# A change to a kernel

A Trainium2 kernel in raw Bass. Each change is traced through the code before it is run; then its result is given, and at the end why.

## The inputs

The reference program's inputs, by name, type and shape:

~~~text
x: float32 [8, 128, 512]
ctx_4096: float32 [8, 128, 512]
pos_BxS2: int32 [8, 128]
mask_BxSxS2_ik0: int32 [8, 128, 128]
g_xattn: float32 [1]
g_ffn: float32 [1]
L0_xattn_Wq: float32 [512, 4096]
L0_xattn_Wk: float32 [512, 1024]
L0_xattn_Wv: float32 [512, 1024]
L0_xattn_Wo: float32 [4096, 512]
L0_ffn_w12: float32 [1024, 512]
L0_ffn_b12: float32 [1024]
L0_ffn_w3: float32 [512, 512]
L0_ffn_b3: float32 [512]
~~~

## The kernel

This version passes the check below.

~~~python
import concourse.bass as bass
import numpy as np
from concourse import mybir
from contextlib import ExitStack
F32 = mybir.dt.float32
F32R = mybir.dt.float32r
I32 = mybir.dt.int32
ALU = mybir.AluOpType
ACT = mybir.ActivationFunctionType
B, S, E = 8, 128, 512
H, KVH, D = 32, 8, 128
GH = H // KVH
KT = E // 128
TOK = B * S
HB = B // 2
HT = HB * S
M = 512
MAX_POS, THETA = 512, 10000.0
EPS = 1e-5
SCORE_SCALE = -1.0 / float(np.sqrt(np.float32(D)))
MASKED = float(2.0 ** 100)
NEWTON = 3
NEWTON_OPS = 2 + 3 * NEWTON
UNITS = 2 * KVH
BLOCKS = 6 * UNITS
AHEAD = 7
PAIRS = 2 * UNITS
RAW = 5
W_FIRST, W_GROUP = 6, 10
def rope_table():
    inv_freq = (1.0 / THETA ** (np.arange(0, D, 2, dtype=np.float32) / np.float32(D))).astype(np.float32)
    angle = np.arange(MAX_POS, dtype=np.float32)[:, None] * inv_freq[None, :]
    c, s = np.cos(angle), np.sin(angle)
    return np.ascontiguousarray(np.concatenate([c, c, s, -s], axis=1).astype(np.float32))
def block_of(f):
    return f % 6
def ropes_until(u2, j):
    return 5 * u2 + (1 if j == 0 else j)
def build(nc, x, ctx, pos, mask, g_x, g_f, Wq, Wk, Wv, Wo, w12, b12, w3, b3, out):
    table = nc.inline_tensor(rope_table(), "rope_table")
    table = table.ap() if hasattr(table, "ap") else table
    es = ExitStack()
    base = (nc.sbuf_base + 31) // 32 * 32
    at = {"top": base}
    def place(name, shape, dt, offset=None):
        size = int(np.prod(shape[1:])) * 4
        if offset is None:
            offset = at["top"]
            at["top"] += (size + 31) // 32 * 32
        at[name] = offset
        return nc.alloc_sbuf_tensor_at(name, shape, dt, offset=offset)
    def sem(name):
        return es.enter_context(nc.semaphore(name))
    with es:
        xT_hi, xT_lo = place("xT_hi", [128, KT, TOK], F32R), place("xT_lo", [128, KT, TOK], F32R)
        cT_hi, cT_lo = place("cT_hi", [128, KT, TOK], F32R), place("cT_lo", [128, KT, TOK], F32R)
        resid = place("resid", [128, B, E], F32)
        wq_hi, wq_lo = place("wq_hi", [128, GH, KT * 128], F32R), place("wq_lo", [128, GH, KT * 128], F32R)
        wk_hi, wk_lo = place("wk_hi", [128, KT * 128], F32R), place("wk_lo", [128, KT * 128], F32R)
        wv_hi, wv_lo = place("wv_hi", [128, KT * 128], F32R), place("wv_lo", [128, KT * 128], F32R)
        wo_hi, wo_lo = place("wo_hi", [128, GH, E], F32R), place("wo_lo", [128, GH, E], F32R)
        raw = place("raw", [128, RAW, 512], F32)
        cosT, sinT = place("cosT", [128, TOK], F32), place("sinT", [128, TOK], F32)
        mfill = place("mfill", [128, B, S], F32)
        q32 = place("q32", [128, 2, GH, HT], F32)
        q_hi, q_lo = place("q_hi", [128, 2, GH, S], F32R), place("q_lo", [128, 2, GH, S], F32R)
        k_parts = place("k_parts", [128, 2, HB, 2 * S], F32R)
        v_hi, v_lo = place("v_hi", [128, 2, HB, D], F32R), place("v_lo", [128, 2, HB, D], F32R)
        k32, v32 = place("k32", [128, HT], F32), place("v32", [128, HT], F32)
        t_cos, t_sin = place("t_cos", [128, 2, HT], F32), place("t_sin", [128, 2, HT], F32)
        prob = place("prob", [128, 2, GH, S], F32)
        pT_hi, pT_lo = place("pT_hi", [128, 2, GH, S], F32R), place("pT_lo", [128, 2, GH, S], F32R)
        o_hi, o_lo = place("o_hi", [128, 2, GH, S], F32R), place("o_lo", [128, 2, GH, S], F32R)
        xnorm = place("xnorm", [128, 2, E], F32, at["prob"])
        ident = place("ident", [128, 128], F32)
        small = place("small", [128, 128], F32)
        ctx_raw = place("ctx_raw", [128, B, E], F32, at["q32"])
        rope_tok = place("rope_tok", [128, B, 256], F32, at["pT_hi"])
        mask_raw = place("mask_raw", [128, B, S], I32, at["o_hi"])
        ffn_raw = place("ffn_raw", [128, 4, 512], F32, at["wk_hi"])
        ffn_raw2 = place("ffn_raw2", [128, 4, 512], F32, at["q32"])
        xnorm2 = place("xnorm2", [128, 4, E], F32, at["cosT"])
        act1_hi = place("act1_hi", [128, 4, HT], F32R, at["q32"])
        act1_lo = place("act1_lo", [128, 4, HT], F32R, at["q32"] + 4 * HT * 4)
        b3_row = place("b3_row", [128, E], F32, at["k32"])
        pos_raw = place("pos_raw", [128, B], I32)
        pos_fix = place("pos_fix", [128, B], I32)
        b12_col = place("b12_col", [128, 8], F32)
        def col(i, n=1):
            return small[:, i:i + n]
        nmin = [small[:, 0:4], small[:, 4:8]]
        psum_row = [small[:, 8:12], small[:, 12:16]]
        rrow = [small[:, 16:20], small[:, 20:24]]
        tg_x, tg_f = col(24), col(25)
        graw = col(26, 2)
        mv = small[:, 32:48].rearrange("p (b t) -> p b t", t=2)
        var = col(48, 8)
        rstd = col(56, 8)
        newton = col(80, 8)
        posf = col(64, 8)
        stats = small[:, 72:78]
        def bank(name, n=1):
            return es.enter_context(nc.psum_tensor(name, [128, 512 * n], F32))
        f_bank = [bank("f_bank0"), bank("f_bank1")]
        s_banks, t_bank, pv_bank = bank("s_banks", 2), bank("t_bank"), bank("pv_bank")
        o_bank = [bank("o_bank0"), bank("o_bank1")]
        s_parts = s_banks[:, :].rearrange("p (h two k) -> p h two k", h=GH, two=2)
        tile_bank = [s_banks[:, 0:512], s_banks[:, 512:1024], o_bank[0][:, :], o_bank[1][:, :]]
        up_bank = [s_banks[:, 0:512], s_banks[:, 512:1024], t_bank[:, :], pv_bank[:, :]]
        x_loaded = [sem(f"x_loaded{i}") for i in range(B)]
        ctx_loaded = [sem(f"ctx_loaded{i}") for i in range(B)]
        pos_loaded, mask_loaded, gate_loaded, bias_loaded = sem("pos_loaded"), sem("mask_loaded"), sem("gate_loaded"), sem("bias_loaded")
        rope_loaded = [sem(f"rope_loaded{i}") for i in range(B)]
        raw_loaded = [sem(f"raw_loaded{i}") for i in range(RAW)]
        ffn_loaded = [sem(f"ffn_loaded{i}") for i in range(7)]
        out_stored = sem("out_stored")
        ident_zero, ident_done = sem("ident_zero"), sem("ident_done")
        dve_small, act_small = sem("dve_small"), sem("act_small")
        dve_xn, pe_tile, act_tile, dve_tile = sem("dve_xn"), sem("pe_tile"), sem("act_tile"), sem("dve_tile")
        pe_block, pe_vT, pe_score, pe_pT, pe_pv, pe_out = (sem(n) for n in ("pe_block", "pe_vT", "pe_score", "pe_pT", "pe_pv", "pe_out"))
        dve_rot, pool_rope, act_khi, pool_klo = (sem(n) for n in ("dve_rot", "pool_rope", "act_khi", "pool_klo"))
        act_v32, act_vhi, dve_vlo = (sem(n) for n in ("act_v32", "act_vhi", "dve_vlo"))
        act_qhi, pool_qlo = sem("act_qhi"), sem("pool_qlo")
        dve_mask, act_exp, dve_recip, pool_norm = (sem(n) for n in ("dve_mask", "act_exp", "dve_recip", "pool_norm"))
        act_pThi, dve_pTlo, act_ohi, dve_olo, dve_acc = (sem(n) for n in ("act_pThi", "dve_pTlo", "act_ohi", "dve_olo", "dve_acc"))
        act_whi, pool_wlo = sem("act_whi"), sem("pool_wlo")
        pe_up, act_silu, dve_gate, act_ghi, dve_glo, pe_down, dve_out, dve_st, dve_b3, bias3_loaded, dve_masked = (sem(n) for n in (
            "pe_up", "act_silu", "dve_gate", "act_ghi", "dve_glo", "pe_down", "dve_out", "dve_st", "dve_b3", "bias3_loaded", "dve_masked"))
        dve_newton = sem("dve_newton")
        block = es.enter_context(nc.Block())
        def f32(ap):
            return ap.bitcast(F32)
        def last_unit(g, c):
            return isinstance(g, int) and 2 * g + c // 2 == UNITS - 1
        def chunk_src(kind, group):
            if kind == 0 or kind == 1:
                w = Wk if kind == 0 else Wv
                return w[:, bass.ds(group * D, D)].rearrange("(t p) c -> p t c", p=128)
            return Wq[:, bass.ds(group * (GH * D) + (kind - 2) * D, D)].rearrange("(t p) c -> p t c", p=128)
        def wo_src(group, h):
            return Wo[bass.ds(group * (GH * D) + h * D, D), :]
        def chunk_dst(kind):
            if kind == 0:
                return wk_hi[:, :], wk_lo[:, :]
            if kind == 1:
                return wv_hi[:, :], wv_lo[:, :]
            return wq_hi[:, kind - 2, :], wq_lo[:, kind - 2, :]
        def pair_chunks(g, c):
            r, G = c % 4, g + c // 4
            def chunk(off, dst, free):
                return W_GROUP * G + off + 1, off % RAW, 16 * (W_GROUP // RAW * G + off // RAW + 1), dst, free
            if r == 0:
                first = isinstance(G, int) and G == 0
                return [chunk(W_FIRST + h, (wo_hi[:, h, :], wo_lo[:, h, :]), None if first else (pe_out, 8 * G)) for h in range(GH)]
            if isinstance(G, int) and G == KVH - 1:
                return []
            return [chunk(W_GROUP + kind, chunk_dst(kind), (pe_block, 12 * G + 6 + kind + 1)) for kind in {1: [0, 1, 2], 2: [3, 4, 5], 3: []}[r]]
        def rope_slot(idx):
            return (ropes_until(idx // 6, idx % 6) - 1) % 2
        TILES = [("ctx", b) for b in range(4)] + [("rope", 0), ("rope", 1)] + [("x", b) for b in range(4)] + \
                [("ctx", b) for b in range(4, 8)] + [("x", b) for b in range(4, 8)] + [("rope", 2), ("rope", 3)]
        FFN_T = len(TILES)
        H_T = FFN_T + 12
        def tile_of(what, b):
            return TILES.index((what, b))
        def ffn_tile_src(t):
            if t < RAW:
                return raw[:, t, :], raw_loaded[t], 16 * ((W_FIRST + W_GROUP * KVH - 6 + t) // RAW + 1)
            if t < RAW + 4:
                return ffn_raw[:, t - RAW, :], ffn_loaded[t - RAW], 16
            return ffn_raw2[:, t - RAW - 4, :], ffn_loaded[t - RAW], 16
        @block.sync
        def _(sp):
            def rows(dst, src, b, s):
                sp.dma_start(dst[:, b, :], src[b]).then_inc(s[b], 16)
            def first_chunk(s):
                sp.dma_start(raw[:, s, :].rearrange("p (t c) -> p t c", t=KT), chunk_src(s, 0)).then_inc(raw_loaded[s], 16)
            for b in range(4):
                rows(ctx_raw, ctx, b, ctx_loaded)
            first_chunk(0)
            first_chunk(1)
            for b in range(4):
                rows(resid, x, b, x_loaded)
            for s in range(2, RAW):
                first_chunk(s)
            for b in range(4, 8):
                rows(ctx_raw, ctx, b, ctx_loaded)
            for b in range(4, 8):
                rows(resid, x, b, x_loaded)
            sp.dma_start(mask_raw[:, :, :], mask.rearrange("b q k -> q b k")).then_inc(mask_loaded, 16)
            def load_chunk(s, slot, src, parts):
                sp.wait_ge(act_whi, s - RAW + 1)
                sp.wait_ge(pool_wlo, s - RAW + 1)
                dst = raw[:, slot, :]
                if parts:
                    dst = dst.rearrange("p (t c) -> p t c", t=KT)
                sp.dma_start(dst, src).then_inc(raw_loaded[slot], 16)
            load_chunk(5, 0, chunk_src(5, 0), True)
            def group_loads(G, last):
                s0 = W_FIRST + W_GROUP * G
                for h in range(GH):
                    load_chunk(s0 + h, (W_FIRST + h) % RAW, wo_src(G, h), False)
                if not last:
                    for k in range(6):
                        load_chunk(s0 + 4 + k, (W_FIRST + 4 + k) % RAW, chunk_src(k, G + 1), True)
            with sp.Fori(0, KVH - 1) as G:
                group_loads(G, False)
            group_loads(KVH - 1, True)
            for t in range(12):
                dst, s, _ = ffn_tile_src(t)
                if t < RAW:
                    sp.wait_ge(act_whi, W_FIRST + W_GROUP * KVH - 6 + t - RAW + 1)
                    sp.wait_ge(pool_wlo, W_FIRST + W_GROUP * KVH - 6 + t - RAW + 1)
                elif t == RAW:
                    sp.wait_ge(pe_block, BLOCKS - 4)
                elif t == RAW + 4:
                    sp.wait_ge(act_qhi, 4 * (UNITS - 1))
                    sp.wait_ge(pool_qlo, 4 * (UNITS - 1))
                src = w12[t * 128:(t + 1) * 128, :] if t < 8 else w3[(t - 8) * 128:(t - 7) * 128, :]
                sp.dma_start(dst, src).then_inc(s, 16)
            sp.wait_ge(act_khi, UNITS)
            sp.wait_ge(pool_klo, UNITS)
            sp.dma_start(b3_row[:, :], b3.partition_broadcast(128)).then_inc(bias3_loaded, 16)
            for b in range(B):
                sp.wait_ge(dve_out, b + 1)
                sp.dma_start(out[b], resid[:, b, :]).then_inc(out_stored, 16)
            sp.wait_ge(out_stored, 16 * B)
        @block.tensor
        def _(pe):
            def three(dst, st, mv_, start, stop):
                nc.tensor.matmul(dst, st[0], mv_[0], start=start, stop=False)
                nc.tensor.matmul(dst, st[0], mv_[1], start=False, stop=False)
                return nc.tensor.matmul(dst, st[1], mv_[0], start=False, stop=stop)
            def transpose4(dst, src):
                for t in range(4):
                    mm = nc.tensor.transpose(dst[:, t * 128:(t + 1) * 128], src(t), ident[:, :])
                return mm
            def tile(what, b):
                t = tile_of(what, b)
                if t >= 4:
                    pe.wait_ge(act_tile, t - 3)
                    pe.wait_ge(dve_tile, t - 3)
                if what == "ctx":
                    pe.wait_ge(ctx_loaded[b], 16)
                    mm = transpose4(tile_bank[t % 4], lambda k: ctx_raw[:, b, k * 128:(k + 1) * 128])
                elif what == "x":
                    pe.wait_ge(dve_xn, b + 1)
                    mm = transpose4(tile_bank[t % 4], lambda k: xnorm[:, b % 2, k * 128:(k + 1) * 128])
                else:
                    pe.wait_ge(rope_loaded[2 * b], 16)
                    pe.wait_ge(rope_loaded[2 * b + 1], 16)
                    mm = transpose4(tile_bank[t % 4], lambda k: rope_tok[:, 2 * b + k % 2, (k // 2) * 128:(k // 2 + 1) * 128])
                mm.then_inc(pe_tile, 1)
            def tiles_done(t):
                pe.wait_ge(act_tile, t + 1)
                pe.wait_ge(dve_tile, t + 1)
            def project(kind, half, bank, wready):
                pe.wait_ge(act_whi, wready)
                pe.wait_ge(pool_wlo, wready)
                hi, lo = chunk_dst(kind)
                mh, ml = (cT_hi, cT_lo) if kind < 2 else (xT_hi, xT_lo)
                for k in range(KT):
                    w = slice(k * 128, (k + 1) * 128)
                    tk = slice(half * HT, (half + 1) * HT)
                    mm = three(bank[:, :], (hi[:, w], lo[:, w]), (mh[:, k, tk], ml[:, k, tk]), k == 0, k == KT - 1)
                mm.then_inc(pe_block, 1)
            def bank_free(g, idx):
                p = idx - 2
                u2, j = 2 * g + p // 6, p % 6
                if j == 1:
                    pe.wait_ge(act_v32, u2 + 1)
                else:
                    pe.wait_ge(dve_rot, ropes_until(u2, j))
            def first_block(f):
                if f >= 2:
                    bank_free(0, f)
                project(f % 6, f // 6, f_bank[f % 2], f % 6 + 1)
            pe.wait_ge(ident_done, 1)
            for b in range(4):
                tile("ctx", b)
            tiles_done(tile_of("ctx", 3))
            first_block(0)
            first_block(1)
            tile("rope", 0)
            tile("rope", 1)
            for b in range(4):
                tile("x", b)
            pe.wait_ge(act_v32, 1)
            transpose4(pv_bank, lambda b: v32[:, b * 128:(b + 1) * 128]).then_inc(pe_vT, 1)
            tiles_done(tile_of("x", 3))
            for f in range(2, 6):
                first_block(f)
            for b in range(4, 8):
                tile("ctx", b)
            tiles_done(tile_of("ctx", 7))
            first_block(6)
            for b in range(4, 8):
                tile("x", b)
            tile("rope", 2)
            tile("rope", 3)
            tiles_done(len(TILES) - 1)
            def block_slot(g, c, i):
                idx = AHEAD + 3 * c + i
                if isinstance(g, int) and 12 * g + idx >= BLOCKS:
                    return
                bank_free(g, idx)
                G = g + idx // 12
                project(idx % 6, (idx // 6) % 2, f_bank[idx % 2], W_GROUP * G + idx % 6 + 1)
            def scores(g, c, k):
                n, sl = 8 * g + 2 * c + k, k
                u2, b = 2 * g + c // 2, 2 * (c % 2) + k
                pe.wait_ge(act_qhi, n + 1)
                pe.wait_ge(pool_qlo, n + 1)
                if k == 0:
                    pe.wait_ge(act_khi, u2 + 1)
                    pe.wait_ge(pool_klo, u2 + 1)
                if not (isinstance(n, int) and n < 1):
                    pe.wait_ge(dve_masked, 2 * n)
                ks = (c // 2) % 2
                for h in range(GH):
                    nc.tensor.matmul(s_banks[:, 256 * h:256 * (h + 1)], q_hi[:, sl, h, :], k_parts[:, ks, b, :], start=True, stop=False)
                    mm = nc.tensor.matmul(s_banks[:, 256 * h:256 * h + 128], q_lo[:, sl, h, :], k_parts[:, ks, b, 0:128], start=False, stop=True)
                mm.then_inc(pe_score, 1)
            def prob_transpose(g, c, k):
                n = 8 * g + 2 * c + k
                pe.wait_ge(pool_norm, n + 1)
                pe.wait_ge(act_pThi, n)
                pe.wait_ge(dve_pTlo, n)
                transpose4(t_bank, lambda h: prob[:, k, h, :]).then_inc(pe_pT, 1)
            def pv(g, c, k):
                n = 8 * g + 2 * c + k
                u2, b = 2 * g + c // 2, 2 * (c % 2) + k
                pe.wait_ge(act_pThi, n + 1)
                pe.wait_ge(dve_pTlo, n + 1)
                done = u2 + 1 if last_unit(g, c) else u2 + 2
                pe.wait_ge(act_vhi, done)
                pe.wait_ge(dve_vlo, done)
                pe.wait_ge(act_ohi, n)
                pe.wait_ge(dve_olo, n)
                vs = (c // 2) % 2
                three(pv_bank[:, :], (v_hi[:, vs, b, :], v_lo[:, vs, b, :]),
                      (pT_hi[:, k].rearrange("p h s -> p (h s)"), pT_lo[:, k].rearrange("p h s -> p (h s)")), True, True).then_inc(pe_pv, 1)
            def out_proj(n, k, w_count):
                pe.wait_ge(act_ohi, n + 1)
                pe.wait_ge(dve_olo, n + 1)
                pe.wait_ge(act_whi, w_count)
                pe.wait_ge(pool_wlo, w_count)
                pe.wait_ge(dve_acc, n + 1)
                for h in range(GH):
                    mm = three(o_bank[k][:, :], (o_hi[:, k, h, :], o_lo[:, k, h, :]), (wo_hi[:, h, :], wo_lo[:, h, :]), h == 0, h == GH - 1)
                mm.then_inc(pe_out, 1)
            def pair(g, c):
                first = isinstance(g, int) and 4 * g + c == 0
                u_next = 2 * g + c // 2 + 1
                scores(g, c, 0)
                block_slot(g, c, 0)
                scores(g, c, 1)
                block_slot(g, c, 1)
                if c % 2 == 0:
                    if first:
                        pe.wait_ge(act_vhi, 1)
                        pe.wait_ge(dve_vlo, 1)
                    pe.wait_ge(act_v32, u_next + 1)
                    if not first:
                        pe.wait_ge(act_ohi, 8 * g + 2 * c)
                        pe.wait_ge(dve_olo, 8 * g + 2 * c)
                    transpose4(pv_bank, lambda b: v32[:, b * 128:(b + 1) * 128]).then_inc(pe_vT, 1)
                wcount = wo_count(g + (c - 1) // 4)
                prob_transpose(g, c, 0)
                if not first:
                    out_proj(8 * g + 2 * c - 2, 0, wcount)
                pv(g, c, 0)
                prob_transpose(g, c, 1)
                if not first:
                    out_proj(8 * g + 2 * c - 1, 1, wcount)
                pv(g, c, 1)
                block_slot(g, c, 2)
            def wo_count(G):
                return W_FIRST + W_GROUP * G + GH
            def last_pair(c):
                g, wcount = KVH - 1, wo_count(KVH - 1)
                tiles = iter(range(5 * c - 8, 5 * c - 3))
                scores(g, c, 0)
                out_proj(8 * g + 2 * c - 2, 0, wcount)
                scores(g, c, 1)
                out_proj(8 * g + 2 * c - 1, 1, wcount)
                ffn_tile(next(tiles))
                prob_transpose(g, c, 0)
                ffn_tile(next(tiles))
                ffn_tile(next(tiles))
                pv(g, c, 0)
                prob_transpose(g, c, 1)
                ffn_tile(next(tiles))
                ffn_tile(next(tiles))
                pv(g, c, 1)
            def ffn_tile(t):
                src, loaded, count = ffn_tile_src(t)
                pe.wait_ge(loaded, count)
                if t < 2:
                    bank_free(KVH - 1, 12 + t)
                else:
                    tiles_done(FFN_T + t - 2)
                transpose4(f_bank[t % 2], lambda k: src[:, k * 128:(k + 1) * 128]).then_inc(pe_tile, 1)
            pair(0, 0)
            with pe.Fori(0, KVH - 1) as g:
                for c in range(1, 5):
                    pair(g, c)
            pair(KVH - 1, 1)
            ffn_tile(0)
            ffn_tile(1)
            last_pair(2)
            last_pair(3)
            def h_tile(b):
                pe.wait_ge(dve_xn, B + b + 1)
                tiles_done(H_T + b - 2)
                transpose4(f_bank[b % 2], lambda k: xnorm2[:, b % 4, k * 128:(k + 1) * 128]).then_inc(pe_tile, 1)
            def up(half, m):
                i = 4 * half + m
                if i >= 2:
                    pe.wait_ge(dve_gate, i - 1)
                for part in range(2):
                    for k in range(KT):
                        w = slice((4 * part + m) * 128, (4 * part + m + 1) * 128)
                        tk = slice(half * HT, (half + 1) * HT)
                        mm = three(up_bank[2 * (i % 2) + part], (cT_hi[:, k, w], cT_lo[:, k, w]),
                                   (xT_hi[:, k, tk], xT_lo[:, k, tk]), k == 0, k == KT - 1)
                mm.then_inc(pe_up, 1)
            def down(half, b):
                n = 4 * half + b
                a_hi, a_lo = (wo_hi, wo_lo) if half == 0 else (act1_hi, act1_lo)
                if b == 0:
                    pe.wait_ge(act_ghi, 4 * (half + 1))
                    pe.wait_ge(dve_glo, 4 * (half + 1))
                if n == 0:
                    pe.wait_ge(dve_acc, 8 * KVH + 2)
                if n >= 2:
                    pe.wait_ge(dve_out, n - 1)
                for m in range(4):
                    ts = slice(b * 128, (b + 1) * 128)
                    mm = three(o_bank[n % 2][:, :], (a_hi[:, m, ts], a_lo[:, m, ts]), (wq_hi[:, m, :], wq_lo[:, m, :]), m == 0, m == 3)
                mm.then_inc(pe_down, 1)
            n_last = 8 * KVH
            out_proj(n_last - 2, 0, wo_count(KVH - 1))
            out_proj(n_last - 1, 1, wo_count(KVH - 1))
            for b in range(4):
                h_tile(b)
            tiles_done(H_T + 3)
            for m in range(3):
                up(0, m)
            for b in range(4, 8):
                h_tile(b)
            up(0, 3)
            tiles_done(H_T + 7)
            up(1, 0)
            up(1, 1)
            for b in range(4):
                down(0, b)
            up(1, 2)
            up(1, 3)
            for b in range(4):
                down(1, b)
        def k4(bank):
            return bank.rearrange("p (k s) -> p k s", k=4)
        def ffn_tile_dst(t, part):
            if t < 8:
                return (cT_hi, cT_lo)[part][:, :, t * 128:(t + 1) * 128]
            return (wq_hi, wq_lo)[part][:, :, (t - 8) * 128:(t - 7) * 128]
        @block.scalar
        def _(act):
            act.dma_start(pos_raw[:, :], pos.rearrange("b s -> s b"), allow_slow_non_contiguous=True).then_inc(pos_loaded, 16)
            act.dma_start(graw[:, 0:1], g_x.partition_broadcast(128)).then_inc(gate_loaded, 16)
            act.dma_start(graw[:, 1:2], g_f.partition_broadcast(128)).then_inc(gate_loaded, 16)
            act.dma_start(b12_col[:, :], b12.rearrange("(t p) -> p t", p=128), allow_slow_non_contiguous=True).then_inc(bias_loaded, 16)
            def hi(dst, src, s):
                nc.scalar.activation(dst, src, ACT.Copy).then_inc(s, 1)
            act.wait_ge(gate_loaded, 32)
            nc.scalar.activation(small[:, 24:26], graw, ACT.Tanh).then_inc(act_small, 1)
            def tile_copy(what, b):
                t = tile_of(what, b)
                act.wait_ge(pe_tile, t + 1)
                if what == "rope":
                    hi(cosT[:, b * 256:(b + 1) * 256], tile_bank[t % 4][:, 0:256], act_tile)
                else:
                    dst = cT_hi if what == "ctx" else xT_hi
                    hi(dst[:, :, b * 128:(b + 1) * 128], k4(tile_bank[t % 4]), act_tile)
            def split_chunk(done, slot, loaded, dst, free):
                act.wait_ge(raw_loaded[slot], loaded)
                if free is not None:
                    act.wait_ge(*free)
                hi(dst[0], raw[:, slot, :], act_whi)
            def first_chunk(s):
                split_chunk(s + 1, s % RAW, 16 * (s // RAW + 1), chunk_dst(s), None)
            def exps(g, c, k):
                n = 8 * g + 2 * c + k
                act.wait_ge(dve_mask, n + 1)
                for h in range(GH):
                    e = nc.scalar.activation(prob[:, k, h, :], prob[:, k, h, :], ACT.Exp, bias=nmin[k][:, h:h + 1],
                                             scale=-1.0, accum_out=psum_row[k][:, h:h + 1])
                e.then_inc(act_exp, 1)
            def v_copy(g, c):
                u2 = 2 * g + c // 2 + 1
                act.wait_ge(pe_block, 6 * u2 + 2)
                act.wait_ge(pe_vT, u2)
                hi(v32[:, :], f_bank[1][:, :], act_v32)
            def v_hi_copy(u2, vs):
                act.wait_ge(pe_vT, u2 + 1)
                if not (isinstance(u2, int) and u2 < 2):
                    act.wait_ge(pe_pv, 4 * u2 - 4)
                hi(v_hi[:, vs], k4(pv_bank[:, :]), act_vhi)
            def k_hi_copy(u2, ks):
                act.wait_ge(pool_rope, ropes_until(u2, 0))
                if not (isinstance(u2, int) and u2 < 2):
                    act.wait_ge(pe_score, 4 * u2 - 4)
                hi(k_parts[:, ks, :, 0:S], k4(k32[:, :]), act_khi)
            def q_hi_copy(n, u2, qs, k, b):
                act.wait_ge(pool_rope, 5 * u2 + 5)
                if not (isinstance(n, int) and n < 2):
                    act.wait_ge(pe_score, n - 1)
                hi(q_hi[:, k], q32[:, qs, :, b * S:(b + 1) * S], act_qhi)
            def pT_hi_copy(g, c, k):
                n = 8 * g + 2 * c + k
                act.wait_ge(pe_pT, n + 1)
                if not (isinstance(n, int) and n < 2):
                    act.wait_ge(pe_pv, n - 1)
                hi(pT_hi[:, k], k4(t_bank[:, :]), act_pThi)
            def o_hi_copy(g, c, k):
                n = 8 * g + 2 * c + k
                act.wait_ge(pe_pv, n + 1)
                if not (isinstance(n, int) and n < 2):
                    act.wait_ge(pe_out, n - 1)
                hi(o_hi[:, k], k4(pv_bank[:, :]), act_ohi)
            for b in range(4):
                tile_copy("ctx", b)
            first_chunk(0)
            first_chunk(1)
            act.wait_ge(pe_block, 2)
            hi(v32[:, :], f_bank[1][:, :], act_v32)
            tile_copy("rope", 0)
            tile_copy("rope", 1)
            first_chunk(2)
            for b in range(4):
                tile_copy("x", b)
            v_hi_copy(0, 0)
            for s in range(3, 6):
                first_chunk(s)
            k_hi_copy(0, 0)
            for b in range(4, 8):
                tile_copy("ctx", b)
            for b in range(4, 8):
                tile_copy("x", b)
            tile_copy("rope", 2)
            tile_copy("rope", 3)
            q_hi_copy(0, 0, 0, 0, 0)
            q_hi_copy(1, 0, 0, 1, 1)
            def ffn_tile_copy(t):
                act.wait_ge(pe_tile, FFN_T + t + 1)
                hi(ffn_tile_dst(t, 0), k4(f_bank[t % 2][:, :]), act_tile)
            def pair(g, c):
                u2 = 2 * g + c // 2
                chunks = pair_chunks(g, c)
                exps(g, c, 0)
                if c % 2 == 0:
                    v_copy(g, c)
                if c % 4:
                    for ch in chunks[:1]:
                        split_chunk(*ch)
                exps(g, c, 1)
                if c % 2 == 0:
                    k_hi_copy(u2 + 1, (c // 2 + 1) % 2)
                    v_hi_copy(u2 + 1, (c // 2 + 1) % 2)
                pT_hi_copy(g, c, 0)
                if c % 4:
                    for ch in chunks[1:]:
                        split_chunk(*ch)
                o_hi_copy(g, c, 0)
                pT_hi_copy(g, c, 1)
                next_queries(g, c)
                if c % 4 == 0:
                    for ch in chunks:
                        split_chunk(*ch)
                o_hi_copy(g, c, 1)
            def next_queries(g, c):
                for k in range(2):
                    q_hi_copy(8 * g + 2 * c + 2 + k, 2 * g + (c + 1) // 2, ((c + 1) // 2) % 2, k, 2 * ((c + 1) % 2) + k)
            def last_pair(c):
                g = KVH - 1
                tiles = iter(range(5 * c - 8, 5 * c - 3))
                exps(g, c, 0)
                exps(g, c, 1)
                ffn_tile_copy(next(tiles))
                pT_hi_copy(g, c, 0)
                ffn_tile_copy(next(tiles))
                ffn_tile_copy(next(tiles))
                o_hi_copy(g, c, 0)
                pT_hi_copy(g, c, 1)
                if c == 2:
                    next_queries(g, c)
                ffn_tile_copy(next(tiles))
                ffn_tile_copy(next(tiles))
                o_hi_copy(g, c, 1)
            pair(0, 0)
            with act.Fori(0, KVH - 1) as g:
                for c in range(1, 5):
                    pair(g, c)
            pair(KVH - 1, 1)
            ffn_tile_copy(0)
            ffn_tile_copy(1)
            last_pair(2)
            last_pair(3)
            def h_copy(b):
                act.wait_ge(pe_tile, H_T + b + 1)
                hi(xT_hi[:, :, b * 128:(b + 1) * 128], k4(f_bank[b % 2][:, :]), act_tile)
            def gate(half, m):
                i = 4 * half + m
                a_hi = wo_hi if half == 0 else act1_hi
                act.wait_ge(pe_up, i + 1)
                if i >= 2:
                    act.wait_ge(dve_gate, i - 1)
                nc.scalar.activation(t_cos[:, i % 2, :], up_bank[2 * (i % 2)], ACT.Silu, bias=b12_col[:, m:m + 1]).then_inc(act_silu, 1)
                act.wait_ge(dve_gate, i + 1)
                if i == 0:
                    act.wait_ge(pe_out, 8 * KVH)
                hi(a_hi[:, m, :], t_sin[:, i % 2, :], act_ghi)
            for b in range(4):
                h_copy(b)
            act.wait_ge(bias_loaded, 16)
            for m in range(3):
                gate(0, m)
            for b in range(4, 8):
                h_copy(b)
            gate(0, 3)
            for m in range(4):
                gate(1, m)
        @block.gpsimd
        def _(pool):
            pool.memset(ident[:, :], 0.0).then_inc(ident_zero, 1)
            pool.wait_ge(ident_zero, 1)
            pool.affine_select(out=ident[:, :], in_=ident[:, :], compare_op=ALU.not_equal, fill=1.0, base=0,
                               pattern=[[-1, 128]], channel_multiplier=1).then_inc(ident_done, 1)
            pool.wait_ge(dve_small, 3)
            def gather(b):
                pool.indirect_dma_start(rope_tok[:, b, :], None, table[:, :],
                                        bass.IndirectOffsetOnAxis(ap=pos_fix[:, b:b + 1], axis=0)).then_inc(rope_loaded[b], 16)
            def minus(dst, a, b_, s):
                nc.gpsimd.tensor_tensor(dst, a, b_, ALU.subtract).then_inc(s, 1)
            def split_chunk(done, slot, loaded, dst, free):
                pool.wait_ge(act_whi, done)
                minus(dst[1], raw[:, slot, :], f32(dst[0]), pool_wlo)
            def rope_add(g, idx):
                u2, j = 2 * g + idx // 6, idx % 6
                cnt = ropes_until(u2, j)
                ts = rope_slot(idx)
                pool.wait_ge(dve_rot, cnt)
                fixed = isinstance(g, int)
                if j == 0:
                    if not (fixed and 12 * g + idx < 6):
                        pool.wait_ge(act_khi, u2)
                        pool.wait_ge(pool_klo, u2)
                    dst = k32[:, :]
                else:
                    if not (fixed and 12 * g + idx < 12):
                        pool.wait_ge(act_qhi, 4 * u2 - 4)
                        pool.wait_ge(pool_qlo, 4 * u2 - 4)
                    dst = q32[:, (idx // 6) % 2, j - 2, :]
                nc.gpsimd.tensor_tensor(dst, t_cos[:, ts, :], t_sin[:, ts, :], ALU.add).then_inc(pool_rope, 1)
            def k_lo_split(u2, ks):
                pool.wait_ge(act_khi, u2 + 1)
                minus(k_parts[:, ks, :, S:2 * S], k4(k32[:, :]), f32(k_parts[:, ks, :, 0:S]), pool_klo)
            def q_lo_split(n, qs, k, b):
                pool.wait_ge(act_qhi, n + 1)
                minus(q_lo[:, k], q32[:, qs, :, b * S:(b + 1) * S], f32(q_hi[:, k]), pool_qlo)
            def norm(g, c, k):
                n = 8 * g + 2 * c + k
                pool.wait_ge(dve_recip, n + 1)
                nc.gpsimd.tensor_tensor(prob[:, k], prob[:, k], rrow[k].unsqueeze(2).to_broadcast([128, GH, S]), ALU.mult).then_inc(pool_norm, 1)
            def first_chunk(s):
                split_chunk(s + 1, s % RAW, None, chunk_dst(s), None)
            for b in range(4):
                gather(b)
            first_chunk(0)
            first_chunk(1)
            for b in range(4, 8):
                gather(b)
            first_chunk(2)
            rope_add(0, 0)
            for s in range(3, 6):
                first_chunk(s)
            k_lo_split(0, 0)
            for f in range(2, 6):
                rope_add(0, f)
            q_lo_split(0, 0, 0, 0)
            q_lo_split(1, 0, 1, 1)
            def pair(g, c):
                u2 = 2 * g + c // 2
                idx = AHEAD + 3 * c
                chunks = pair_chunks(g, c)
                norm(g, c, 0)
                rope_add(g, idx - 1)
                if c % 4:
                    for ch in chunks[:1]:
                        split_chunk(*ch)
                if c % 2:
                    rope_add(g, idx)
                norm(g, c, 1)
                if c % 2 == 0:
                    k_lo_split(u2 + 1, (c // 2 + 1) % 2)
                if c % 4:
                    for ch in chunks[1:2]:
                        split_chunk(*ch)
                rope_add(g, idx + 1)
                if c % 4:
                    for ch in chunks[2:]:
                        split_chunk(*ch)
                next_queries(g, c)
                if c % 4 == 0:
                    for ch in chunks:
                        split_chunk(*ch)
            def next_queries(g, c):
                for k in range(2):
                    q_lo_split(8 * g + 2 * c + 2 + k, ((c + 1) // 2) % 2, k, 2 * ((c + 1) % 2) + k)
            pair(0, 0)
            with pool.Fori(0, KVH - 1) as g:
                for c in range(1, 5):
                    pair(g, c)
            pair(KVH - 1, 1)
            norm(KVH - 1, 2, 0)
            norm(KVH - 1, 2, 1)
            next_queries(KVH - 1, 2)
            norm(KVH - 1, 3, 0)
            norm(KVH - 1, 3, 1)
        @block.vector
        def _(dve):
            dve.sem_inc(dve_acc, 2)
            dve.wait_ge(pos_loaded, 16)
            nc.vector.tensor_scalar(posf, pos_raw[:, :], 0.0, float(MAX_POS), ALU.is_lt, ALU.mult).then_inc(dve_small, 1)
            dve.wait_ge(dve_small, 1)
            nc.vector.tensor_tensor(posf, posf, pos_raw[:, :], ALU.add).then_inc(dve_small, 1)
            dve.wait_ge(dve_small, 2)
            nc.vector.tensor_scalar(pos_fix[:, :], posf, 0.0, float(MAX_POS - 1), ALU.max, ALU.min).then_inc(dve_small, 1)
            def lo(dst, src, hi_part, s):
                nc.vector.tensor_tensor(dst, src, f32(hi_part), ALU.subtract).then_inc(s, 1)
            def stats_of(b, s_cnt):
                nc.vector.bn_stats(stats, resid[:, b, :]).then_inc(dve_st, 1)
                dve.wait_ge(dve_st, s_cnt + 1)
                nc.vector.bn_aggr(mv[:, b, :], stats).then_inc(dve_st, 1)
                dve.wait_ge(dve_st, s_cnt + 2)
            def inv_std(b0, b1, done):
                v, y, t = var[:, b0:b1], rstd[:, b0:b1], newton[:, b0:b1]
                def after(op):
                    nonlocal done
                    op.then_inc(dve_newton, 1)
                    done += 1
                    dve.wait_ge(dve_newton, done)
                after(nc.vector.tensor_scalar(v, mv[:, b0:b1, 1], EPS, None, ALU.add))
                after(nc.vector.tensor_scalar(y.bitcast(I32), v.bitcast(I32), -0.5, float(0x5F3759DF), ALU.mult, ALU.add))
                for _ in range(NEWTON):
                    after(nc.vector.scalar_tensor_tensor(out=t, in0=y, scalar=-0.5, in1=y, op0=ALU.mult, op1=ALU.mult))
                    after(nc.vector.tensor_tensor(t, t, v, ALU.mult))
                    after(nc.vector.scalar_tensor_tensor(out=y, in0=t, scalar=1.5, in1=y, op0=ALU.add, op1=ALU.mult))
            def tile_lo(what, b):
                t = tile_of(what, b)
                bank = tile_bank[t % 4]
                dve.wait_ge(act_tile, t + 1)
                if what == "rope":
                    nc.vector.tensor_copy(sinT[:, b * 256:(b + 1) * 256], bank[:, 256:512]).then_inc(dve_tile, 1)
                else:
                    dst, h = (cT_lo, cT_hi) if what == "ctx" else (xT_lo, xT_hi)
                    sl = slice(b * 128, (b + 1) * 128)
                    lo(dst[:, :, sl], k4(bank), h[:, :, sl], dve_tile)
            def normalise(dst, b):
                nc.vector.tensor_scalar(dst, resid[:, b, :], mv[:, b, 0:1], rstd[:, b:b + 1], ALU.subtract, ALU.mult).then_inc(dve_xn, 1)
            def x_stats(b):
                dve.wait_ge(x_loaded[b], 16)
                stats_of(b, 2 * b)
            def x_norm(b):
                if b >= 2:
                    dve.wait_ge(pe_tile, tile_of("x", b - 2) + 1)
                normalise(xnorm[:, b % 2, :], b)
            def rotate(g, idx):
                u2, j, half = 2 * g + idx // 6, idx % 6, (idx // 6) % 2
                fixed = isinstance(g, int)
                bank = f_bank[idx % 2]
                ts = rope_slot(idx)
                f_cnt = 12 * g + idx + 1
                dve.wait_ge(pe_block, f_cnt)
                cnt = ropes_until(u2, j)
                if not (fixed and ropes_until(2 * g + idx // 6, j) <= 2):
                    dve.wait_ge(pool_rope, cnt - 2)
                tk = slice(half * HT, (half + 1) * HT)
                def times(dst, a, b_):
                    if j == 0:
                        return nc.vector.scalar_tensor_tensor(out=dst, in0=a, scalar=SCORE_SCALE, in1=b_, op0=ALU.mult, op1=ALU.mult)
                    return nc.vector.tensor_tensor(dst, a, b_, ALU.mult)
                times(t_cos[:, ts, :], bank[:, :], cosT[:, tk])
                times(t_sin[64:128, ts, :], bank[0:64, :], sinT[0:64, tk])
                times(t_sin[0:64, ts, :], bank[64:128, :], sinT[64:128, tk]).then_inc(dve_rot, 1)
            def v_lo_split(u2, vs):
                dve.wait_ge(act_vhi, u2 + 1)
                lo(v_lo[:, vs], k4(pv_bank[:, :]), v_hi[:, vs], dve_vlo)
            for b in range(4):
                tile_lo("ctx", b)
            for b in range(4):
                x_stats(b)
            inv_std(0, 4, 0)
            x_norm(0)
            x_norm(1)
            tile_lo("rope", 0)
            tile_lo("rope", 1)
            for b in range(4):
                tile_lo("x", b)
                if b < 2:
                    x_norm(b + 2)
            rotate(0, 0)
            v_lo_split(0, 0)
            for b in range(4):
                rotate(0, b + 2)
                x_stats(b + 4)
            inv_std(4, 8, NEWTON_OPS)
            x_norm(4)
            x_norm(5)
            for b in range(4, 8):
                tile_lo("ctx", b)
            for b in range(4, 8):
                tile_lo("x", b)
                if b < 6:
                    x_norm(b + 2)
            tile_lo("rope", 2)
            tile_lo("rope", 3)
            dve.wait_ge(mask_loaded, 16)
            nc.vector.tensor_scalar(mfill[:, :, :], mask_raw[:, :, :], 0.0, MASKED, ALU.is_equal, ALU.mult).then_inc(dve_small, 1)
            def mask_scores(g, c, k):
                n = 8 * g + 2 * c + k
                dve.wait_ge(pe_score, n + 1)
                if not (isinstance(n, int) and n < 2):
                    dve.wait_ge(pe_pT, n - 1)
                b = (2 * c + k) % B
                if first_step(n):
                    dve.wait_ge(dve_small, 4)
                nc.vector.tensor_tensor(prob[:, k], s_parts[:, :, 1, :], mfill[:, b, :].unsqueeze(1).to_broadcast([128, GH, S]),
                                        ALU.add).then_inc(dve_masked, 1)
                dve.wait_ge(dve_masked, 2 * n + 1)
                nc.vector.tensor_tensor(prob[:, k], s_parts[:, :, 0, :], prob[:, k], ALU.add).then_inc(dve_masked, 1)
                dve.wait_ge(dve_masked, 2 * n + 2)
                nc.vector.tensor_reduce(nmin[k], prob[:, k], mybir.AxisListType.X, ALU.min).then_inc(dve_mask, 1)
            def first_step(n):
                return isinstance(n, int) and n == 0
            def recip(g, c, k):
                dve.wait_ge(act_exp, 8 * g + 2 * c + k + 1)
                nc.vector.reciprocal(rrow[k], psum_row[k]).then_inc(dve_recip, 1)
            def pT_lo_split(g, c, k):
                dve.wait_ge(act_pThi, 8 * g + 2 * c + k + 1)
                lo(pT_lo[:, k], k4(t_bank[:, :]), pT_hi[:, k], dve_pTlo)
            def o_lo_split(g, c, k):
                dve.wait_ge(act_ohi, 8 * g + 2 * c + k + 1)
                lo(o_lo[:, k], k4(pv_bank[:, :]), o_hi[:, k], dve_olo)
            def add_out(n, b, k):
                dve.wait_ge(pe_out, n + 1)
                nc.vector.scalar_tensor_tensor(out=resid[:, b, :], in0=o_bank[k][:, :], scalar=tg_x, in1=resid[:, b, :],
                                               op0=ALU.mult, op1=ALU.add).then_inc(dve_acc, 1)
            def ffn_tile_lo(t):
                dve.wait_ge(act_tile, FFN_T + t + 1)
                lo(ffn_tile_dst(t, 1), k4(f_bank[t % 2][:, :]), ffn_tile_dst(t, 0), dve_tile)
            def pair(g, c):
                u2 = 2 * g + c // 2
                idx = AHEAD + 3 * c
                fixed = isinstance(g, int)
                mask_scores(g, c, 0)
                rotate(g, idx - 1)
                recip(g, c, 0)
                mask_scores(g, c, 1)
                if c % 2:
                    rotate(g, idx)
                recip(g, c, 1)
                if c % 2 == 0:
                    v_lo_split(u2 + 1, (c // 2 + 1) % 2)
                pT_lo_split(g, c, 0)
                rotate(g, idx + 1)
                first = fixed and 4 * g + c == 0
                if not first:
                    add_out(8 * g + 2 * c - 2, (2 * c - 2) % B, 0)
                o_lo_split(g, c, 0)
                pT_lo_split(g, c, 1)
                if not first:
                    add_out(8 * g + 2 * c - 1, (2 * c - 1) % B, 1)
                o_lo_split(g, c, 1)
            def last_pair(c):
                g = KVH - 1
                tiles = iter(range(5 * c - 8, 5 * c - 3))
                mask_scores(g, c, 0)
                recip(g, c, 0)
                add_out(8 * g + 2 * c - 2, (2 * c - 2) % B, 0)
                mask_scores(g, c, 1)
                recip(g, c, 1)
                add_out(8 * g + 2 * c - 1, (2 * c - 1) % B, 1)
                ffn_tile_lo(next(tiles))
                pT_lo_split(g, c, 0)
                ffn_tile_lo(next(tiles))
                ffn_tile_lo(next(tiles))
                o_lo_split(g, c, 0)
                pT_lo_split(g, c, 1)
                ffn_tile_lo(next(tiles))
                ffn_tile_lo(next(tiles))
                o_lo_split(g, c, 1)
            def h_stats(b):
                dve.wait_ge(dve_acc, 2 + 8 * (KVH - 1) + b + 1)
                stats_of(b, 2 * B + 2 * b)
            def h_norm(b):
                if b >= 4:
                    dve.wait_ge(pe_tile, H_T + b - 4 + 1)
                normalise(xnorm2[:, b % 4, :], b)
            def h_lo(b):
                dve.wait_ge(act_tile, H_T + b + 1)
                sl = slice(b * 128, (b + 1) * 128)
                lo(xT_lo[:, :, sl], k4(f_bank[b % 2][:, :]), xT_hi[:, :, sl], dve_tile)
            dve.wait_ge(act_small, 1)
            pair(0, 0)
            with dve.Fori(0, KVH - 1) as g:
                for c in range(1, 5):
                    pair(g, c)
            pair(KVH - 1, 1)
            ffn_tile_lo(0)
            ffn_tile_lo(1)
            last_pair(2)
            for b in range(4):
                h_stats(b)
            last_pair(3)
            inv_std(0, 4, 2 * NEWTON_OPS)
            for b in range(4):
                h_norm(b)
            h_stats(4)
            h_stats(5)
            add_out(8 * KVH - 2, 6, 0)
            add_out(8 * KVH - 1, 7, 1)
            for b in range(4):
                h_lo(b)
            h_stats(6)
            h_stats(7)
            inv_std(4, 8, 3 * NEWTON_OPS)
            for b in range(4, 8):
                h_norm(b)
            dve.wait_ge(bias3_loaded, 16)
            def gate(half, m):
                i = 4 * half + m
                a_hi, a_lo = (wo_hi, wo_lo) if half == 0 else (act1_hi, act1_lo)
                dve.wait_ge(act_silu, i + 1)
                if i >= 2:
                    dve.wait_ge(act_ghi, i - 1)
                    dve.wait_ge(dve_glo, i - 1)
                nc.vector.scalar_tensor_tensor(out=t_sin[:, i % 2, :], in0=up_bank[2 * (i % 2) + 1], scalar=b12_col[:, 4 + m:5 + m],
                                               in1=t_cos[:, i % 2, :], op0=ALU.add, op1=ALU.mult).then_inc(dve_gate, 1)
                dve.wait_ge(act_ghi, i + 1)
                lo(a_lo[:, m, :], t_sin[:, i % 2, :], a_hi[:, m, :], dve_glo)
                nc.vector.scalar_tensor_tensor(out=resid[:, i, :], in0=b3_row[:, :], scalar=tg_f, in1=resid[:, i, :],
                                               op0=ALU.mult, op1=ALU.add).then_inc(dve_b3, 1)
            def result(n):
                dve.wait_ge(pe_down, n + 1)
                dve.wait_ge(dve_b3, n + 1)
                nc.vector.scalar_tensor_tensor(out=resid[:, n, :], in0=o_bank[n % 2][:, :], scalar=tg_f, in1=resid[:, n, :],
                                               op0=ALU.mult, op1=ALU.add).then_inc(dve_out, 1)
            for m in range(3):
                gate(0, m)
            for b in range(4, 8):
                h_lo(b)
            gate(0, 3)
            gate(1, 0)
            gate(1, 1)
            for n in range(4):
                result(n)
            gate(1, 2)
            gate(1, 3)
            for n in range(4, 8):
                result(n)
_INS = ['x', 'ctx_4096', 'pos_BxS2', 'mask_BxSxS2_ik0', 'g_xattn', 'g_ffn', 'L0_xattn_Wq', 'L0_xattn_Wk', 'L0_xattn_Wv',
        'L0_xattn_Wo', 'L0_ffn_w12', 'L0_ffn_b12', 'L0_ffn_w3', 'L0_ffn_b3']
_OUTS = [((8, 128, 512), 'float32')]
def kernel(**inputs):
    import numpy as _np
    import concourse.bacc as _bacc
    from concourse import mybir as _mybir
    from concourse.bass_utils import run_bass_kernel_spmd as _run
    nc = _bacc.Bacc("TRN2", target_bir_lowering=False, num_devices=1, dynamic_dma_scratch_size=4096)
    arrays, args = {}, []
    for name in _INS:
        a = _np.ascontiguousarray(inputs[name])
        arrays[f"in_{name}_dram"] = a
        args.append(nc.dram_tensor(f"in_{name}_dram", a.shape, _mybir.dt.from_np(a.dtype), kind="ExternalInput").ap())
    for i, (shape, dtype) in enumerate(_OUTS):
        dt = _mybir.dt.from_np(_np.dtype(dtype))
        args.append(nc.dram_tensor(f"out_{i}_dram", shape, dt, kind="ExternalOutput").ap())
    build(nc, *args)
    r = _run(nc, [arrays], core_ids=[0])
    return r.results[0]["out_0_dram"]
~~~

## The check

Each version is built for the chip and then run in the instruction-level simulator with its race detector on. The run must end, and the outputs must be finite and agree with the reference within bounds. A version can fail by a data race, a semaphore race, a deadlock, NaN or inf, wrong values, a read of memory that it has not written, or a refusal by the build. The simulator fills memory that was never written with NaN and refuses most reads of bytes that still belong to an earlier tile.

## Change 1, to the kernel above

~~~diff
--- before.py
+++ after.py
@@ -864,12 +864,15 @@
                 u2 = 2 * g + c // 2
                 idx = AHEAD + 3 * c
                 fixed = isinstance(g, int)
+                rotate(g, idx - 1)
                 mask_scores(g, c, 0)
-                rotate(g, idx - 1)
-                recip(g, c, 0)
-                mask_scores(g, c, 1)
                 if c % 2:
                     rotate(g, idx)
+                    recip(g, c, 0)
+                    mask_scores(g, c, 1)
+                else:
+                    recip(g, c, 0)
+                    mask_scores(g, c, 1)
                 recip(g, c, 1)
                 if c % 2 == 0:
                     v_lo_split(u2 + 1, (c // 2 + 1) % 2)
~~~

### Trace

1. The diff has one hunk, in the vector engine's `pair`. `rotate(g, idx - 1)` moves ahead of `mask_scores(g, c, 0)`. For odd c, `rotate(g, idx)` moves ahead of `recip(g, c, 0)` and `mask_scores(g, c, 1)`. Even c otherwise keeps its order. The rotates touch `f_bank`, `cosT`, `sinT`, `t_cos`, `t_sin`, `dve_rot`; the rest touch `s_banks`, `prob`, `nmin`, `rrow`. No semaphore or operand is added.

2. Can the earlier `rotate(g, idx - 1)` deadlock? It waits for `pe_block >= 12*g + idx`, that is block 6+3c. PE issues that block as `block_slot(g, c-1, 2)` (7+3(c-1)+2 = 6+3c), the last thing in the previous pair. For pair(0,0) it is `first_block(6)`. Weights: c=2 needs block 12, kind 0 of the next group, split in pair 1. c=3 needs block 15, kind 3, split in pair 2. `bank_free` there concerns block 4+3c: a rotate of pair c-1, or the V copy on ACT when c is odd. Nothing needs the vector engine's pair c. The wait closes.

3. The other wait is `pool_rope >= cnt - 2`. At c=1, block 9 has cnt 8 at g=0 and needs 6, block 6, which Pool adds in pair 0 after `norm(0,0,0)`. At c=2, block 12 has cnt 11 and needs 9, block 10, added in pair 1. Both precede pair c, so no cycle arises. The slot alternation and its WAR guard on `t_cos`/`t_sin` are unchanged.

4. Can odd c's early `rotate(g, idx)` deadlock? Its block 7+3c is `block_slot(g, c, 0)`, issued between `scores(g, c, 0)` and `scores(g, c, 1)`. Its bank needs block 5+3c rotated, which is the previous pair's `rotate(idx+1)`. The weight at c=3 is kind 4, split in pair 2. The Pool count needed is block 5+3c, added at the previous pair's `rope_add(g, idx + 1)`. PE's `scores(g, c, 1)` needs `dve_masked` from `mask_scores(g, c, 0)`, still earlier. The last unrolled trip, `pair(KVH - 1, 1)`, uses blocks 93, 94, 95, all below BLOCKS = 96. No cycle.

5. `f_bank`: for even c the block 6+3c is even, bank 0, while ACT's `v_copy` reads `f_bank[1]`. PE refills a bank only after its `bank_free` wait. No PSUM collision is introduced.

6. The moved rotate used to inherit the ordering of `mask_scores`' wait `pe_score >= n + 1`. What did that wait supply in pair(0,0)? `rotate(0, 6)` is half 1, so tk is 512..1023, reading `cosT[:, 512:1024]` and `sinT` at the same columns. These come from tiles rope 2 and rope 3, t = 18 and 19.

7. `cosT` is written by ACT with `act_tile`. `tile_lo("rope", 3)` waits `act_tile >= 20`, so the vector engine has seen those writes. This half closes.

8. `sinT[:, 512:1024]` is written by the vector engine itself: `nc.vector.tensor_copy(sinT[:, b * 256:(b + 1) * 256], ...).then_inc(dve_tile, 1)`. The Trainium skill's VectorE page says the pipeline drain does not make a same-engine read after write safe; a completion semaphore is wanted. Is there one? After `tile_lo("rope", 3)` the queue has `wait_ge(mask_loaded, 16)`, the `mfill` tensor_scalar, `wait_ge(act_small, 1)`, then the rotate's `pe_block >= 7` and `pool_rope >= 4`.

9. None of these follows `dve_tile` reaching 20. `mask_loaded` is a load issued without a wait; `act_small` is the early Tanh. `first_block(6)` precedes `tile("rope", 2)` on PE, so `pe_block = 7` comes before those tiles are even transposed. Pool count 4 covers the first four ropes of unit 0.

10. Formerly PE ran `tiles_done(len(TILES) - 1)`, waiting `dve_tile >= 20`, before `scores(0, 0, 0)`; `pe_score >= 1` then carried the order back. Compare the prologue's `rotate(0, 0)`: `tile_lo("x", 3)` waits `act_tile >= 10`, behind PE's `dve_tile >= 6`, which covers rope tiles 0 and 1. Half 1 loses its counterpart.

11. Could the intervening `mfill` op excuse it? The same page reports that one intervening op removed the stale read in measurement, so values may well be right. It is still not a semaphore edge. The code waits on its own semaphores even across other ops, as in `dve.wait_ge(dve_b3, n + 1)` and `dve.wait_ge(dve_small, 4)`. A race detector working by semaphore order would see the pair as unordered.

12. Later pairs read `sinT` after earlier `pe_score` waits, so only the first trip is exposed. Deadlock and slot reuse closed. The forecast is a data race on `sinT[:, 512:1024]` between the rope 2 and 3 copies and `rotate(0, 6)`; the remaining doubt is whether the detector accepts vector-queue order.

Verdict before the run: it fails with a data race (chance of passing: 14 in 100).

### Result

The version failed with a data race.

~~~text
RaceCondition: Single-core race (core 0)
READ(sinT_64) without proper synchronization with prior op WRITE(sinT_64) which is DVE instruction #84, but this READ is only synchronized with DVE instructions through #81.
Prior Instruction I-3096 : DVE TensorCopy wait:S[act_tile]>=19 out=[dt.float32@sinT_64_set+512:[[1024, 128], [1, 256]]] in=[dt.float32@o_bank0_set+256:[[512, 128], [1, 256]]]  update:S[dve_tile]++1
Current Instruction I-3105 : DVE TensorScalarPtr out=[dt.float32@t_sin_75_set+66048:[[1024, 64], [1, 512]]] in=[dt.float32@f_bank0_set:[[512, 64], [1, 512]], -0.0883883491610206, dt.float32@sinT_64_set+512:[[1024, 64], [1, 512]]] op0=AluOpType.mult reverse0=False op1=AluOpType.mult reverse1=False apply_transpose=False is_tensor_scalar_addr=False is_scalar_tensor_tensor=True is_tensor_tensor_scan=False negate_second_output=False 
~~~

## Trying a fix

Steps 8 to 10 found it. I-3096 is `tile_lo("rope", 2)`, writing `sinT` columns 512 to 767. I-3105 is `rotate(0, 6)`, reading from 512. The write is vector instruction #84; the read is ordered only through #81. The first trip needs a wait on `dve_tile` reaching 20.

~~~diff
--- before.py
+++ after.py
@@ -917,4 +917,5 @@
                 lo(xT_lo[:, :, sl], k4(f_bank[b % 2][:, :]), xT_hi[:, :, sl], dve_tile)
             dve.wait_ge(act_small, 1)
+            dve.wait_ge(dve_tile, FFN_T)
             pair(0, 0)
             with dve.Fori(0, KVH - 1) as g:
~~~

`FFN_T` is 20, so the wait needs the completion of both last `sinT` copies before `pair(0, 0)` and every later rotate. Those increments come from earlier instructions of the same queue, and the next ones from `ffn_tile_lo`, so neither a deadlock nor an uncounted early increment arises. The `cosT` writes, rope slots and banks already have their waits. The remaining risk is a second race, hidden by this one, at an odd pair's earlier rotate. Chance of passing: 91 in 100.

The patched version passed the check.

The run confirms that one `dve_tile` wait ended the report, with both early rotates of the change kept and no second race behind them; the patched version was not run on a chip. The patch cures the fault. The count 20 covers both the rope 2 and the rope 3 copy, so it adds no order beyond what `rotate(0, 6)` needs. It gives up no part of the change, and the code shows no other place to mend.

## Why change 1 failed

The rule is the checker's, and the message shows it applied: a vector-engine read of bytes that the vector engine wrote needs a semaphore path from the write's completion, or an explicit drain.

In the passing kernel `mask_scores(0, 0, 0)` stood first and waited `pe_score >= 1`. PE issues that score after `tiles_done(len(TILES) - 1)`, which waits `dve_tile >= 20`.

On a chip, harm is unlikely: the VectorE page measured that one intervening DVE op removes such a stale read, and here the `mfill` op and the `t_cos` multiply stand after both copies (not run). The page still wants a semaphore.

The trace in hindsight. Steps 8 to 10 decided it, and they hold: the self-written `sinT` columns, the waits that do not reach `dve_tile` 20, and the lost `pe_score` path. The result settles step 12's doubt: vector-queue order does not satisfy the detector, even across step 11's intervening op. The message names the rope 2 copy only; the rope 3 copy is unordered by the same code, though no message shows it. The patched version keeps the early rotates of steps 2 to 4, and its run ended, which agrees with those steps finding no deadlock.

To carry over. When an instruction is moved ahead of a wait on the same engine, list every earlier write of bytes it reads or writes, and every earlier read of bytes it writes, that the wait ordered, directly or indirectly, the engine's own included; in PSUM list also every earlier access by another engine, reads included, to the same bank and 32-partition quadrant. On the vector engine, find another semaphore path for each, or an explicit drain where the earlier access is the engine's own, on the first trip and on every later one.
